# A change to a kernel

A Trainium2 kernel in raw Bass. Each change is traced through the code before it is run; then its result is given, and at the end why.

## The inputs

The reference program's inputs, by name, type and shape:

~~~text
x: float32 [1, 64, 256, 256]
L0_conv_pair: float32 [1, 256, 256, 128]
L0_conv_Wq: float32 [256, 256]
L0_conv_bq: float32 [256]
L0_conv_Wk: float32 [256, 256]
L0_conv_bk: float32 [256]
L0_conv_Wv: float32 [256, 256]
L0_conv_bv: float32 [256]
L0_conv_Wpb: float32 [128, 8]
L0_conv_bpb: float32 [8]
L0_conv_Wo: float32 [256, 256]
L0_conv_bo: float32 [256]
L0_conv_gamma: float32 [256]
L0_conv_beta: float32 [256]
L1_conv_z: float32 [1, 256, 33]
L1_conv_Xw1: float32 [33, 64]
L1_conv_Xb1: float32 [64]
L1_conv_Xw2: float32 [64, 64]
L1_conv_Xb2: float32 [64]
L1_conv_Xw3: float32 [64, 64]
L1_conv_Xb3: float32 [64]
L1_conv_Xwo: float32 [64, 64]
L1_conv_Xfreq: float32 [1, 64]
L1_conv_Yw1: float32 [33, 64]
L1_conv_Yb1: float32 [64]
L1_conv_Yw2: float32 [64, 64]
L1_conv_Yb2: float32 [64]
L1_conv_Yw3: float32 [64, 64]
L1_conv_Yb3: float32 [64]
L1_conv_Ywo: float32 [64, 64]
L1_conv_Yfreq: float32 [1, 64]
L1_conv_bias: float32 [64]
L2_conv_z: float32 [1, 256, 33]
L2_conv_Xw1: float32 [33, 64]
L2_conv_Xb1: float32 [64]
L2_conv_Xw2: float32 [64, 64]
L2_conv_Xb2: float32 [64]
L2_conv_Xw3: float32 [64, 64]
L2_conv_Xb3: float32 [64]
L2_conv_Xwo: float32 [64, 64]
L2_conv_Xfreq: float32 [1, 64]
L2_conv_Yw1: float32 [33, 64]
L2_conv_Yb1: float32 [64]
L2_conv_Yw2: float32 [64, 64]
L2_conv_Yb2: float32 [64]
L2_conv_Yw3: float32 [64, 64]
L2_conv_Yb3: float32 [64]
L2_conv_Ywo: float32 [64, 64]
L2_conv_Yfreq: float32 [1, 64]
L2_conv_bias: float32 [64]
L3_conv_z: float32 [1, 256, 33]
L3_conv_Xw1: float32 [33, 64]
L3_conv_Xb1: float32 [64]
L3_conv_Xw2: float32 [64, 64]
L3_conv_Xb2: float32 [64]
L3_conv_Xw3: float32 [64, 64]
L3_conv_Xb3: float32 [64]
L3_conv_Xwo: float32 [64, 64]
L3_conv_Xfreq: float32 [1, 64]
L3_conv_Yw1: float32 [33, 64]
L3_conv_Yb1: float32 [64]
L3_conv_Yw2: float32 [64, 64]
L3_conv_Yb2: float32 [64]
L3_conv_Yw3: float32 [64, 64]
L3_conv_Yb3: float32 [64]
L3_conv_Ywo: float32 [64, 64]
L3_conv_Yfreq: float32 [1, 64]
L3_conv_bias: float32 [64]
~~~

## The kernel

This version passes the check below. Parts that the changes do not touch are left out, as marked.

~~~python
import math
from contextlib import ExitStack
import concourse.bass as bass
from concourse import mybir
import numpy as np
L = 256
D = 256
P = 128
B = L // P
H = 8
HD = D // H
Q = H // 4
C_PAIR = 128
LAYERS = 3
HALF = 64
PAD = L + P
LN_EPS = 1e-5
ROUND = 1.5 * 2.0 ** 23
TWO_PI = (6.28125, 0.0019350051879882812, 3.019916e-07)
PI_BELOW = 3.1415925
PAIR_ROWS = 16
def build(nc, x, xT, pairT, w, wpb, bpb, bcol, brow, zT, w1, w2, fbias, decay, ident, cbias, out):
    fp32 = mybir.dt.float32
    f32r = mybir.dt.float32r
    ALU = mybir.AluOpType
    ACT = mybir.ActivationFunctionType
    N = x.shape[0]
    SCALE = 1.0 / math.sqrt(HD)
    filters_dram = nc.dram_tensor("filters_dram", (LAYERS, P, PAD), fp32, kind="Internal").ap()
    pb_dram = nc.dram_tensor("pb_dram", (H, L, L), fp32, kind="Internal").ap()
    with ExitStack() as ctx:
        def sb(name, shape, dtype=fp32):
            return ctx.enter_context(nc.sbuf_tensor(name, shape, dtype))
        def bank(name):
            return ctx.enter_context(nc.psum_tensor(name, [P, 512], fp32))
        def sem(name):
            return ctx.enter_context(nc.semaphore(name))
        W = sb("W", [P, 4, B, D])
        WS = sb("WS", [P, 4, 2, B, D], f32r)
# ... lines 40 to 58 left out
        PB = sb("PB", [P, H, B, L])
        XT = sb("XT", [P, B, L])
        XR = sb("XR", [P, B, D])
        XTS = sb("XTS", [P, 2, B, L], f32r)
        QK = sb("QK", [P, 2, Q, L])
        QKS = sb("QKS", [P, 4, Q, L], f32r)
        STACK = sb("STACK", [P, 4, 2, Q, L], f32r)
        V = sb("V", [P, B, D])
        PR = sb("PR", [P, H, B, L])
        PT = sb("PT", [P, H, B, L])
# ... lines 69 to 72 left out
        AO = sb("AO", [P, 2, Q, L], f32r)
        Y = sb("Y", [P, B, D])
# ... lines 75 to 79 left out
        X = sb("X", [P, B, D])
        U = sb("U", [P, L])
        US = sb("US", [P, 2, L], f32r)
        OUT = sb("OUT", [P, B, D])
        TP = sb("TP", [P, LAYERS, 2, L])
        TYS = sb("TYS", [P, LAYERS, 2, L], f32r)
        S_bank = [bank("S_bank0"), bank("S_bank1")]
        T_bank = [bank("T_bank0"), bank("T_bank1")]
        A_bank = [bank("A_bank0"), bank("A_bank1")]
        C_bank = [bank("C_bank0"), bank("C_bank1")]
        PAIR_BANKS = (T_bank, (A_bank[1], C_bank[1]))
# ... lines 91 to 110 left out
        k_done, k_ready = sem("k_done"), sem("k_ready")
        v_done, v_ready = sem("v_done"), sem("v_ready")
# ... lines 113 to 121 left out
        pt_even, pt_odd = sem("pt_even"), sem("pt_odd")
        av_done = sem("av_done")
        ao_high, ao_low = sem("ao_high"), sem("ao_low")
        wo_done = sem("wo_done")
        xr_biased = sem("xr_biased")
        res_done = sem("res_done")
# ... lines 128 to 135 left out
        def exists(channel):
            return not isinstance(channel, int) or 0 <= channel < N
        def over_channels(eng, step):
            for n in range(3):
                step(n)
            with eng.Fori(3, N - 2) as n:
                step(n)
            for n in range(N - 2, N + 2):
                step(n)
        def wait(eng, s, value):
            if not (isinstance(value, int) and value <= 0):
                eng.wait_ge(s, value)
        def wait_apart(eng, s, value, idle):
            if not (isinstance(value, int) and value <= 0):
                eng.wait_ge(s, value)
                eng.sem_inc(idle, 1)
        def toeplitz_product(psum, lhs, tile, signal):
            for m in range(B):
                cols = slice(m * L, (m + 1) * L)
                nc.tensor.matmul(psum[:, cols], lhs[:, 0, m * P:(m + 1) * P], tile[:, ::-1],
                                 start=True, stop=False)
                last = nc.tensor.matmul(psum[:, m * L + P:(m + 1) * L], lhs[:, 1, m * P:(m + 1) * P],
                                        tile[:, :P - 1:-1], start=False, stop=True)
            last.then_inc(signal, 1)
        def split_toeplitz_product(psum, layer, low_ready, signal):
            def wide(m, up, tp, start=False, stop=False):
                return nc.tensor.matmul(psum[:, m * L:(m + 1) * L], US[:, up, m * P:(m + 1) * P],
                                        TYS[:, layer, tp, ::-1], start=start, stop=stop)
            for m in range(B):
# ... lines 165 to 168 left out
                if m == 0:
                    nc.tensor.wait_ge(u_low, low_ready)
                last = wide(m, 1, 0, stop=True)
            last.then_inc(signal, 1)
        PARTS = ((1, 0), (0, 1), (0, 0))
        def project_T(psum, which, signal):
            for m in range(Q):
                for i, (wp, xp) in enumerate(PARTS):
                    for k in range(B):
                        last = nc.tensor.matmul(psum[:, m * L:(m + 1) * L], WS[:, which, wp, k, m * P:(m + 1) * P],
                                                XTS[:, xp, k, :], start=(i + k == 0),
                                                stop=(i + k == len(PARTS) + B - 2))
            last.then_inc(signal, 1)
        def stack(eng, k, c):
            wait(eng, s_done, 8 * (k - 1) + (2 * c + 2))
            eng.wait_ge(qks_step, 4 * k + 4)
            for g, parts in enumerate((slice(0, 3, 2), slice(1, 3, 1), slice(0, 4, 3), slice(1, 4, 2))):
                eng.dma_start(STACK[32 * g:32 * g + 32, c, :, :, :].bitcast(fp32),
                              QKS[32 * c:32 * c + 32, parts, :, :].bitcast(fp32)).then_inc(stack_loaded[c], 16)
        def load_toeplitz(eng, n, layer):
            src = bass.AP(tensor=filters_dram.tensor, offset=filters_dram.offset + n * PAD + layer * P * PAD,
                          ap=[[1, P], [HALF * PAD, 2], [1, L]])
            eng.dma_start(TP[:, layer, :, :], src).then_inc(toep_loaded[layer], 16)
        block = ctx.enter_context(nc.Block())
        @block.sync
        def _(sp):
            def load_pair(u, chunk):
                sp.dma_start(pair_sb[u][:, :], pairT[:, bass.ds(chunk * (PAIR_ROWS * L), PAIR_ROWS * L)])\
                    .then_inc(pair_loaded[u], 16)
            def load_xt(n):
                sp.dma_start(XT[:, :, :], xT[bass.ds(n, 1), :, :].rearrange("a (k p) l -> p (a k) l", p=P))\
                    .then_inc(xt_loaded, 16)
            def load_x(n):
                sp.dma_start(XR[:, :, :], x[bass.ds(n, 1), :, :].rearrange("a (b p) d -> p (a b) d", p=P))\
                    .then_inc(xr_loaded, 16)
# ... lines 204 to 211 left out
            for dst, src in ((bcol_sb, bcol), (ident_sb, ident), (cbias_sb, cbias)):
                sp.dma_start(dst[tuple(slice(None) for _ in src.shape)], src).then_inc(const_loaded, 16)
            sp.dma_start(brow_sb[:, :, :], bass.AP(tensor=brow.tensor, offset=brow.offset,
                                                   ap=[[0, P], [D, 3], [1, D]])).then_inc(const_loaded, 16)
            load_xt(0)
            load_x(0)
            def load_pairs(g):
                for u in range(2):
                    sp.wait_ge(pb_mm, 2 * g + (u + 1))
                    load_pair(u, 2 * g + (u + 2))
            def load_pb(b, first, rows, chunks):
                for u in range(2):
                    sp.wait_ge(pb_stored[u], 64 * (chunks // 2))
                src = bass.AP(tensor=pb_dram.tensor, offset=pb_dram.offset + (b * P + first) * L,
                              ap=[[L, rows], [L * L, H], [1, L]])
                sp.dma_start(PB[first:first + rows, :, b, :], src).then_inc(pb_loaded, 16)
            CHUNKS = L // PAIR_ROWS
# ... lines 229 to 244 left out
            def step(n):
                def next_toeplitz(layer):
                    if exists(n - 2) and exists(n - 1):
                        sp.wait_ge(c_done, 6 * (n - 2) + (2 * layer + 2))
                        load_toeplitz(sp, n - 1, layer)
                def next_stack(c):
                    if exists(n) and exists(n + 1):
                        stack(sp, n + 1, c)
                def next_xt():
                    if exists(n) and exists(n + 2):
                        sp.wait_ge(xts_ready, 2 * n + 4)
                        load_xt(n + 2)
                def next_x():
                    if exists(n - 1) and exists(n):
                        sp.wait_ge(res_done, n)
                        load_x(n)
                def store():
                    if exists(n - 2):
                        sp.wait_ge(x_ready, 3 * (n - 2) + 3)
                        sp.dma_start(out[bass.ds(n - 2, 1), :, :].rearrange("a (b p) d -> p (a b) d", p=P),
                                     OUT[:, :, :]).then_inc(out_stored, 16)
                next_xt()
                next_toeplitz(0)
                next_stack(0)
                next_toeplitz(1)
                next_stack(1)
                next_x()
                store()
                next_stack(2)
                next_stack(3)
                next_toeplitz(2)
            over_channels(sp, step)
            sp.wait_ge(out_stored, 16 * N)
        @block.tensor
        def _(pe):
            def filter_layer(stage):
                if stage:
                    pe.wait_ge(filt_sin, stage)
                for layer in range(LAYERS):
                    dst = S_bank[layer // 2][:, (layer % 2) * L:(layer % 2 + 1) * L]
                    for s in range(2):
                        rows = slice(HALF * s, HALF * (s + 1))
                        lhs = w1_sb[rows, layer, :] if stage == 0 else w2_sb[rows, stage - 1, layer, :]
                        rhs = zT_sb[rows, layer, :] if stage == 0 else hid[rows, layer, :]
                        last = nc.tensor.matmul(dst[rows, :], lhs, rhs, start=True, stop=True)
                last.then_inc(filt_mm, 1)
            def pair_chunk(g, first):
                for u in range(2):
                    pe.wait_ge(pair_loaded[u], 16 * g + 16)
                    if not first:
                        pe.wait_ge(pb_copied, 4 * g + (2 * u - 2))
                    for k in range(2):
                        for c in range(4):
                            run = 4 * k + c
                            last = nc.tensor.matmul(PAIR_BANKS[u][k][32 * c:32 * c + 32, :], wpb_sb[:, :],
                                                    pair_sb[u][:, 512 * run:512 * (run + 1)], start=True, stop=True)
                    last.then_inc(pb_mm, 1)
            pe.wait_ge(filt_loaded, 16 * 5)
            filter_layer(0)
# ... lines 304 to 310 left out
            project_T(C_bank[0], 0, q_done)
            project_T(A_bank[0], 1, k_done)
            def scores(n, h):
                if not exists(n):
                    return
                if h % 2 == 0:
                    pe.wait_ge(stack_loaded[h // 2], 64 * n + 64)
                if isinstance(n, int) and n == 0 and h == 0:
                    pe.wait_ge(filt_step, 1 + 3 * 9 + LAYERS)
                wait(pe, max_done, 16 * n + (2 * h - 2))
                for b in range(B):
                    last = nc.tensor.matmul(S_bank[h % 2][:, b * L:(b + 1) * L],
                                            STACK[:, h // 2, 0, h % 2, b * P:(b + 1) * P],
                                            STACK[:, h // 2, 1, h % 2, :], start=True, stop=True)
                last.then_inc(s_done, 1)
            def values(n):
                if not exists(n):
                    return
                pe.wait_ge(k_ready, 2 * n + 2)
                for t in range(B):
                    for i, (wp, xp) in enumerate(PARTS):
                        for k in range(B):
                            last = nc.tensor.matmul(A_bank[0][:, t * D:(t + 1) * D],
                                                    XTS[:, xp, k, t * P:(t + 1) * P], WS[:, 2, wp, k, :],
                                                    start=(i + k == 0), stop=(i + k == len(PARTS) + B - 2))
                last.then_inc(v_done, 1)
            def transposes(n, h):
                if not exists(n):
                    return
                pe.wait_ge(norm_done, 16 * n + (2 * h + 2))
                wait(pe, (pt_even, pt_odd)[h % 2], 4 * n + h // 2)
                for b in range(B):
                    for j in range(B):
                        last = nc.tensor.transpose(T_bank[h % 2][:, j * L + b * P:j * L + (b + 1) * P],
                                                   PR[:, h, b, j * P:(j + 1) * P], ident_sb[:, :])
                last.then_inc(t_done, 1)
            def attend(n, q):
                if not exists(n):
                    return
                pe.wait_ge(pt_even, 4 * n + (2 * q + 2))
                pe.wait_ge(pt_odd, 4 * n + (2 * q + 2))
                if q == 0:
                    pe.wait_ge(v_ready, n + 1)
                    wait(pe, res_done, n)
                else:
                    pe.wait_ge(ao_low, 2 * n + 1)
                for j in range(B):
                    for c in range(4):
                        h = 4 * q + c
                        last = nc.tensor.matmul(A_bank[1][32 * c:32 * c + 32, q * L:(q + 1) * L],
                                                V[:, j, HD * h:HD * (h + 1)], PT[:, h, j, :],
                                                start=(j == 0), stop=(j == B - 1))
                last.then_inc(av_done, 1)
            def project_out(n):
                if not exists(n):
                    return
                pe.wait_ge(ao_low, 2 * n + 2)
                for b in range(B):
                    for i, (wp, ap) in enumerate(PARTS):
                        for k in range(Q):
                            last = nc.tensor.matmul(A_bank[1][:, b * D:(b + 1) * D],
                                                    AO[:, ap, k, b * P:(b + 1) * P], WS[:, 3, wp, k, :],
                                                    start=(i + k == 0), stop=(i + k == len(PARTS) + Q - 2))
                last.then_inc(wo_done, 1)
            def next_q(k):
                if not exists(k):
                    return
                pe.wait_ge(xts_ready, 2 * k + 2)
                wait(pe, u_low, 3 * (k - 3) + 1)
                project_T(C_bank[0], 0, q_done)
            def next_k(k):
                if not exists(k):
                    return
                pe.wait_ge(v_ready, k)
                project_T(A_bank[0], 1, k_done)
            def conv(m, layer, side):
                if not exists(m):
                    return
                if side == 0:
                    pe.wait_ge(toep_loaded[layer], 16 * m + 16)
                    if layer == 0:
                        pe.wait_ge(x1_ready, 2 * m + 2)
                        wait(pe, u_low, 3 * m)
                    else:
                        pe.wait_ge(x_ready, 3 * m + layer)
                    if layer < 2:
                        last_q = 2 * m + 6 + 2 * layer
                        pe.wait_ge(q_ready, min(last_q, 2 * N) if isinstance(m, int) else last_q)
                    toeplitz_product(C_bank[0], X if layer else X1, TP[:, layer, 0, :], c_done)
                else:
                    pe.wait_ge(u_ready, 3 * m + (layer + 1))
                    if layer == 0:
                        wait(pe, x_ready, 3 * m)
                    pe.wait_ge(tys_step[layer], 2 * m + 2)
                    split_toeplitz_product(C_bank[1], layer, 3 * m + (layer + 1), c_done)
            values(0)
            next_q(1)
            with pe.Fori(4, L // PAIR_ROWS // 2) as g:
                pair_chunk(g, False)
            pe.wait_ge(pb_copied, 2 * (L // PAIR_ROWS))
            def step(n):
                early = isinstance(n, int) and n == 0
                scores(n, 0)
                if not early:
                    values(n)
                transposes(n - 1, 6)
                scores(n, 1)
                transposes(n - 1, 7)
                conv(n - 2, 0, 0)
                scores(n, 2)
                attend(n - 1, 1)
                scores(n, 3)
                if not early:
                    next_q(n + 1)
                conv(n - 2, 0, 1)
                scores(n, 4)
                transposes(n, 0)
                scores(n, 5)
                transposes(n, 1)
                conv(n - 2, 1, 0)
                next_k(n + 1)
                scores(n, 6)
                transposes(n, 2)
                conv(n - 2, 1, 1)
                scores(n, 7)
                transposes(n, 3)
                project_out(n - 1)
                conv(n - 2, 2, 0)
                transposes(n, 4)
                attend(n, 0)
                transposes(n, 5)
                conv(n - 2, 2, 1)
            over_channels(pe, step)
        @block.scalar
        def _(act):
            def sine(stage):
                act.wait_ge(filt_step, 1 + 9 * (stage + 1))
                nc.scalar.activation(hid[:, :, :], arg[:, :, :], ACT.Sin).then_inc(filt_sin, 1)
            def pair_chunk(g, first):
                for u in range(2):
                    act.wait_ge(pb_mm, 2 * g + (u + 1))
                    if not first:
                        act.wait_ge(pb_stored[u], 64 * g)
                    for k in range(2):
                        nc.scalar.activation(pb_stage[u][:, k, :], PAIR_BANKS[u][k][:, :], ACT.Identity,
                                             bias=bpb_sb[:, 0:1]).then_inc(pb_copied, 1)
                    act.wait_ge(pb_copied, 4 * g + (2 * u + 2))
                    for c in range(4):
                        dst = bass.AP(tensor=pb_dram.tensor,
                                      offset=pb_dram.offset + (2 * g + u) * (PAIR_ROWS * L) + c * 512,
                                      ap=[[L * L, H], [4 * 512, 2], [1, 512]])
                        act.dma_start(dst, pb_stage[u][32 * c:32 * c + H, :, :]).then_inc(pb_stored[u], 16)
            act.wait_ge(wpb_loaded, 32)
            for stage in range(3):
                sine(stage)
                pair_chunk(stage, stage == 0)
            act.wait_ge(filt_step, 1 + 3 * 9 + LAYERS)
            for layer in range(LAYERS):
                act.dma_start(filters_dram[layer], taps[:, layer, :]).then_inc(filt_stored, 16)
            act.wait_ge(const_loaded, 16 * 8)
            nc.scalar.mul(bq_scaled[:, :], bcol_sb[:, 0, :], SCALE).then_inc(bq_ready, 1)
            pair_chunk(3, False)
            def copy_q(n):
                act.wait_ge(q_done, n + 1)
                wait(act, qks_step, 4 * n - 2)
                for q in range(Q):
                    nc.scalar.activation(QK[:, 0, q, :], C_bank[0][:, q * L:(q + 1) * L], ACT.Identity,
                                         bias=bq_scaled[:, q:q + 1], scale=SCALE).then_inc(q_ready, 1)
            def copy_k(n):
                act.wait_ge(k_done, n + 1)
                wait(act, qks_step, 4 * n)
                for q in range(Q):
                    nc.scalar.activation(QK[:, 1, q, :], A_bank[0][:, q * L:(q + 1) * L], ACT.Identity,
                                         bias=bcol_sb[:, 1, q:q + 1]).then_inc(k_ready, 1)
            act.wait_ge(bq_ready, 1)
            copy_q(0)
            copy_k(0)
            pair_chunk(4, False)
            stack(act, 0, 0)
            stack(act, 0, 1)
            with act.Fori(5, L // PAIR_ROWS // 2) as g:
                pair_chunk(g, False)
            nc.scalar.activation(exp_first[:, :], bpb_sb[:, :], ACT.Exp)
            def exps(n, h):
                if not exists(n):
                    return
                for b in range(B):
                    act.wait_ge(max_done, 16 * n + (2 * h + b + 1))
                    nc.scalar.activation(PR[:, h, b, :], PR[:, h, b, :], ACT.Exp, bias=neg_max[:, h, b:b + 1],
                                         scale=-1.0, accum_out=row_sum[:, h, b:b + 1]).then_inc(exp_done, 1)
            def copy_v(n):
                if not exists(n):
                    return
                act.wait_ge(v_done, n + 1)
                wait(act, av_done, 2 * n)
                nc.scalar.copy(V[:, :, :], A_bank[0][:, :]).then_inc(v_ready, 1)
            def copy_pt(n, h):
                if not exists(n):
                    return
                act.wait_ge(t_done, 8 * n + (h + 1))
                nc.scalar.copy(PT[:, h, :, :], T_bank[h % 2][:, :]).then_inc((pt_even, pt_odd)[h % 2], 1)
            def copy_ao(n, q):
                if not exists(n):
                    return
                act.wait_ge(av_done, 2 * n + (q + 1))
                nc.scalar.activation(AO[:, 0, q, :], A_bank[1][:, q * L:(q + 1) * L], ACT.Identity,
                                     bias=bcol_sb[:, 2, q:q + 1]).then_inc(ao_high, 1)
            def copy_u(m, layer):
                if not exists(m):
                    return
                act.wait_ge(c_done, 6 * m + (2 * layer + 1))
                nc.scalar.copy(US[:, 0, :], C_bank[0][:, 0:L])
                nc.scalar.copy(U[:, :], C_bank[0][:, L:2 * L]).then_inc(u_ready, 1)
            def step(n):
                copy_pt(n - 1, 6)
                copy_u(n - 2, 0)
                exps(n, 0)
                exps(n, 1)
                exps(n, 2)
                copy_ao(n - 1, 1)
                if exists(n + 1):
                    copy_q(n + 1)
                copy_v(n)
                exps(n, 3)
                copy_pt(n, 0)
                copy_u(n - 2, 1)
                exps(n, 4)
                if exists(n + 1):
                    copy_k(n + 1)
                copy_pt(n, 2)
                exps(n, 5)
                exps(n, 6)
                copy_pt(n, 3)
                copy_u(n - 2, 2)
                copy_pt(n, 4)
                exps(n, 7)
                copy_ao(n, 0)
                copy_pt(n, 5)
            over_channels(act, step)
        @block.vector
        def _(dve):
            steps = [0]
            def chained(ins):
                steps[0] += 1
                ins.then_inc(filt_step, 1)
                dve.wait_ge(filt_step, steps[0])
            chained(nc.vector.memset(taps[:, :, :], 0.0))
            dve.wait_ge(filt_loaded, 16 * 5)
            for stage in range(3):
                dve.wait_ge(filt_mm, stage + 1)
                for layer in range(LAYERS):
                    chained(nc.vector.tensor_scalar(arg[:, layer, :],
# ... lines 563 to 571 left out
                chained(nc.vector.tensor_scalar(arg[:, :, :], arg[:, :, :], PI_BELOW, -PI_BELOW, ALU.min, ALU.max))
            dve.wait_ge(filt_mm, 4)
            for layer in range(LAYERS):
                chained(nc.vector.tensor_tensor(taps[:, layer, 0:L],
                                                S_bank[layer // 2][:, (layer % 2) * L:(layer % 2 + 1) * L],
                                                decay_sb[:, :], ALU.mult))
            dve.wait_ge(const_loaded, 16 * 8)
            flat = "p w k d -> p w (k d)"
            nc.vector.tensor_copy(WS[:, :, 0, :, :].rearrange(flat), W[:, :, :, :].rearrange(flat)).then_inc(ws_ready, 1)
            dve.wait_ge(ws_ready, 1)
            nc.vector.tensor_tensor(WS[:, :, 1, :, :].rearrange(flat), W[:, :, :, :].rearrange(flat),
                                    WS[:, :, 0, :, :].bitcast(fp32).rearrange(flat), ALU.subtract).then_inc(ws_ready, 1)
            flat_ql = "p q l -> p (q l)"
            def split_high(n, which, ready):
                if not exists(n):
                    return
                dve.wait_ge(ready, 2 * n + 2)
                if which == 0:
                    for c in range(4):
                        wait(dve, stack_loaded[c], 64 * n)
                nc.vector.tensor_copy(QKS[:, 2 * which, :, :].rearrange(flat_ql),
                                      QK[:, which, :, :].rearrange(flat_ql)).then_inc(qks_step, 1)
            def split_low(n, which):
                if not exists(n):
                    return
                dve.wait_ge(qks_step, 4 * n + (2 * which + 1))
                nc.vector.tensor_tensor(QKS[:, 2 * which + 1, :, :].rearrange(flat_ql),
                                        QK[:, which, :, :].rearrange(flat_ql),
                                        QKS[:, 2 * which, :, :].bitcast(fp32).rearrange(flat_ql),
                                        ALU.subtract).then_inc(qks_step, 1)
            split_high(0, 0, q_ready)
            split_low(0, 0)
            split_high(0, 1, k_ready)
            split_low(0, 1)
            dve.wait_ge(pb_loaded, 16 * 3)
            def next_image(m, layer):
                dve.wait_ge(c_done, 6 * m + (2 * layer + 2))
                if layer == LAYERS - 1:
                    wait(dve, out_stored, 16 * m)
                dst = OUT if layer == LAYERS - 1 else X
                nc.vector.scalar_tensor_tensor(dst[:, :, :].rearrange("p b d -> p (b d)"),
                                               (X if layer else X1)[:, :, :].rearrange("p b d -> p (b d)"),
                                               cbias_sb[:, layer, bass.ds(m, 1)], C_bank[1][:, :],
                                               ALU.mult, ALU.add).then_inc(x_ready, 1)
            def image(m, layer):
                if exists(m):
                    next_image(m, layer)
            def image_low(m, layer):
                if not exists(m):
                    return
                dve.wait_ge(u_ready, 3 * m + (layer + 1))
                nc.vector.tensor_tensor(US[:, 1, :], C_bank[0][:, 0:L], US[:, 0, :].bitcast(fp32), ALU.subtract)\
                    .then_inc(u_low, 1)
            def maxima(n, h):
                if not exists(n):
                    return
                wait_apart(dve, s_done, 8 * n + (h + 1), dve_idle)
                for b in range(B):
                    nc.vector.tensor_tensor_reduce(out=PR[:, h, b, :], in0=S_bank[h % 2][:, b * L:(b + 1) * L],
                                                   in1=PB[:, h, b, :], scale=-1.0, scalar=3.0e38, op0=ALU.add,
                                                   op1=ALU.min, accum_out=neg_max[:, h, b:b + 1])\
                        .then_inc(max_done, 1)
            def inverse(n, h):
                if not exists(n):
                    return
                dve.wait_ge(exp_done, 16 * n + (2 * h + 2))
                nc.vector.reciprocal(inv_sum[:, h, :], row_sum[:, h, :]).then_inc(inv_done, 1)
            def copy_pt(n, h):
                if not exists(n):
                    return
                dve.wait_ge(t_done, 8 * n + (h + 1))
                nc.vector.tensor_copy(PT[:, h, :, :].rearrange("p j i -> p (j i)"), T_bank[1][:, :])\
                    .then_inc(pt_odd, 1)
            def attention_low(n, q):
                if not exists(n):
                    return
                dve.wait_ge(ao_high, 2 * n + (q + 1))
                nc.vector.scalar_tensor_tensor(AO[:, 1, q, :], A_bank[1][:, q * L:(q + 1) * L],
                                               bcol_sb[:, 2, q:q + 1], AO[:, 0, q, :].bitcast(fp32),
                                               ALU.add, ALU.subtract).then_inc(ao_low, 1)
            def residual(n):
                if not exists(n):
                    return
                dve.wait_ge(wo_done, n + 1)
                dve.wait_ge(xr_biased, n + 1)
                wait(dve, x1_ready, 2 * n)
                nc.vector.tensor_tensor(Y[:, :, :].rearrange("p b d -> p (b d)"), A_bank[1][:, :],
                                        XR[:, :, :].rearrange("p b d -> p (b d)"), ALU.add).then_inc(res_done, 1)
            def statistics(n):
                if not exists(n):
                    return
                dve.wait_ge(res_done, n + 1)
                for b in range(B):
                    nc.vector.bn_stats(stats[:, b, :], Y[:, b, :]).then_inc(ln_step, 1)
            def centre(n):
                if not exists(n):
                    return
                wait_apart(dve, ln_step, 7 * n + 2, dve_idle)
                for b in range(B):
                    nc.vector.bn_aggr(mean_var[:, b, :], stats[:, b, :]).then_inc(ln_step, 1)
                dve.wait_ge(ln_step, 7 * n + 4)
                nc.vector.tensor_scalar_add(var_eps[:, :], mean_var[:, :, 1], LN_EPS).then_inc(ln_step, 1)
                for b in range(B):
                    nc.vector.scalar_tensor_tensor(Y[:, b, :], Y[:, b, :], mean_var[:, b, 0:1], brow_sb[:, 1, :],
                                                   ALU.subtract, ALU.mult).then_inc(ln_step, 1)
            def normalised(n):
                if not exists(n):
                    return
                dve.wait_ge(ln_step, 7 * n + 7)
                dve.wait_ge(rstd_ready, n + 1)
                wait(dve, x_ready, 3 * n - 2)
                for b in range(B):
                    nc.vector.scalar_tensor_tensor(X1[:, b, :], Y[:, b, :], rstd[:, b:b + 1], brow_sb[:, 2, :],
                                                   ALU.mult, ALU.add).then_inc(x1_ready, 1)
            def step(n):
                attention_low(n - 1, 0)
                maxima(n, 0)
                copy_pt(n - 1, 7)
                maxima(n, 1)
                image_low(n - 2, 0)
                inverse(n, 0)
                maxima(n, 2)
                inverse(n, 1)
                maxima(n, 3)
                image(n - 2, 0)
                split_high(n + 1, 0, q_ready)
                inverse(n, 2)
                maxima(n, 4)
                attention_low(n - 1, 1)
                copy_pt(n, 1)
                inverse(n, 3)
                image_low(n - 2, 1)
                maxima(n, 5)
                maxima(n, 6)
                split_low(n + 1, 0)
                image(n - 2, 1)
                inverse(n, 4)
                split_high(n + 1, 1, k_ready)
                split_low(n + 1, 1)
                residual(n - 1)
                inverse(n, 5)
                inverse(n, 6)
                statistics(n - 1)
                maxima(n, 7)
                image_low(n - 2, 2)
                centre(n - 1)
                inverse(n, 7)
                image(n - 2, 2)
                normalised(n - 1)
            over_channels(dve, step)
        @block.gpsimd
        def _(pool):
            nc.gpsimd.memset(minus_half[:, :], -0.5).then_inc(const_made, 1)
            pool.wait_ge(const_made, 1)
            pool.wait_ge(const_loaded, 16 * 8)
            def split_xt(n):
                wait_apart(pool, xt_loaded, 16 * n + 16, pool_idle)
                wait_apart(pool, v_done, n, pool_idle)
                nc.gpsimd.tensor_scalar(XTS[:, 0, :, :], XT[:, :, :], 1.0, 1.0, ALU.mult, ALU.mult)\
                    .then_inc(xts_ready, 1)
                pool.wait_ge(xts_ready, 2 * n + 1)
                nc.gpsimd.tensor_tensor(XTS[:, 1, :, :], XT[:, :, :], XTS[:, 0, :, :].bitcast(fp32), ALU.subtract)\
                    .then_inc(xts_ready, 1)
            def toeplitz_high(m, layer):
                if not exists(m):
                    return
                wait_apart(pool, toep_loaded[layer], 16 * m + 16, pool_idle)
                wait_apart(pool, c_done, 6 * (m - 1) + (2 * layer + 2), pool_idle)
                nc.gpsimd.tensor_scalar(TYS[:, layer, 0, :], TP[:, layer, 1, :], 1.0, 1.0, ALU.mult, ALU.mult)\
                    .then_inc(tys_step[layer], 1)
            def toeplitz_low(m, layer):
                if not exists(m):
                    return
                pool.wait_ge(tys_step[layer], 2 * m + 1)
                nc.gpsimd.tensor_tensor(TYS[:, layer, 1, :], TP[:, layer, 1, :],
                                        TYS[:, layer, 0, :].bitcast(fp32), ALU.subtract).then_inc(tys_step[layer], 1)
            split_xt(0)
            def normalise(n, h):
                if not exists(n):
                    return
                wait_apart(pool, inv_done, 8 * n + (h + 1), pool_idle)
                for b in range(B):
                    nc.gpsimd.tensor_scalar(PR[:, h, b, :], PR[:, h, b, :], inv_sum[:, h, b:b + 1], 1.0,
                                            ALU.mult, ALU.mult).then_inc(norm_done, 1)
            def bias_x(n):
                if not exists(n):
                    return
                pool.wait_ge(xr_loaded, 16 * n + 16)
                for b in range(B):
                    last = nc.gpsimd.tensor_tensor(XR[:, b, :], XR[:, b, :], brow_sb[:, 0, :], ALU.add)
                last.then_inc(xr_biased, 1)
            def deviation(n):
                if not exists(n):
                    return
                pool.wait_ge(ln_step, 7 * n + 5)
                nc.gpsimd.tensor_tensor(rstd[:, :], var_eps[:, :], minus_half[:, :], ALU.pow).then_inc(rstd_ready, 1)
            def step(n):
                normalise(n - 1, 7)
                if exists(n + 1):
                    split_xt(n + 1)
                toeplitz_high(n - 2, 1)
                normalise(n, 0)
                normalise(n, 1)
                toeplitz_low(n - 2, 1)
                normalise(n, 2)
                normalise(n, 3)
                bias_x(n - 1)
                toeplitz_high(n - 2, 2)
                toeplitz_high(n - 1, 0)
                normalise(n, 4)
                toeplitz_low(n - 2, 2)
                normalise(n, 5)
                toeplitz_low(n - 1, 0)
                normalise(n, 6)
                deviation(n - 1)
            over_channels(pool, step)
def kernel(**inputs):
    import concourse.bacc as bacc
    from concourse.bass_utils import run_bass_kernel_spmd as run
    a = {k: np.asarray(v) for k, v in inputs.items()}
    f32 = np.float32
    x = a["x"][0]
    n = x.shape[0]
    def on_partitions(blocks, width):
        t = np.zeros((P,) + width, f32)
        for s, per_layer in enumerate(blocks):
            for layer, arr in enumerate(per_layer):
                t[HALF * s:HALF * s + arr.shape[0], layer, :arr.shape[1]] = arr
        return t
    def filt(name):
        return [[a[f"L{layer}_conv_{s}{name}"] for layer in range(1, 4)] for s in "XY"]
    zT = on_partitions([[a[f"L{layer}_conv_z"][0, ::-1].T for layer in range(1, 4)]] * 2, (LAYERS, L))
    w1 = on_partitions(filt("w1"), (LAYERS, HALF))
    w2 = np.stack([on_partitions(filt(k), (LAYERS, HALF)) for k in ("w2", "w3", "wo")], 1)
    fbias = np.zeros((P, LAYERS, 4), f32)
    for k, name in enumerate(("b1", "b2", "b3", "freq")):
        for s, arrs in enumerate(filt(name)):
            for layer, arr in enumerate(arrs):
                fbias[HALF * s:HALF * (s + 1), layer, k] = arr.reshape(-1)
    t = np.linspace(0.0, 1.0, L).astype(f32)
    deltas = np.linspace(math.log(0.01) / 1.5, math.log(0.01) / 0.3, n).astype(f32)
    window = np.exp(-np.abs(deltas)[:, None].astype(np.float64) * t[None, ::-1]).astype(f32)
    decay = np.zeros((P, L), f32)
    decay[0:n] = window / (2 * L)
    decay[HALF:HALF + n] = window
    by_pair = np.arange(D).reshape(4, 2, HD).transpose(1, 0, 2).reshape(D)
    wpb = np.zeros((C_PAIR, 32), f32)
    wpb[:, :H] = a["L0_conv_Wpb"]
    bpb = np.zeros((4, 32), f32)
    bpb[:, :H] = a["L0_conv_bpb"]
    arrays = {
        "x": x,
        "xT": x.transpose(0, 2, 1),
        "pairT": a["L0_conv_pair"][0].transpose(2, 0, 1).reshape(C_PAIR, L * L),
        "w": np.stack([a["L0_conv_Wq"][:, by_pair], a["L0_conv_Wk"][:, by_pair], a["L0_conv_Wv"], a["L0_conv_Wo"]]),
        "wpb": wpb,
        "bpb": bpb.reshape(P, 1),
        "bcol": np.stack([b.reshape(Q, P).T for b in
                          (a["L0_conv_bq"][by_pair], a["L0_conv_bk"][by_pair], a["L0_conv_bv"])], 1),
        "brow": np.stack([a[f"L0_conv_{k}"] for k in ("bo", "gamma", "beta")]),
        "zT": zT, "w1": w1, "w2": w2, "fbias": fbias, "decay": decay,
        "ident": np.eye(P, dtype=f32),
        "cbias": np.broadcast_to(np.stack([a[f"L{layer}_conv_bias"] for layer in range(1, 4)]), (P, LAYERS, n)),
    }
    arrays = {f"in_{k}": np.ascontiguousarray(v) for k, v in arrays.items()}
    nc = bacc.Bacc("TRN2", target_bir_lowering=False, num_devices=1)
    args = [nc.dram_tensor(k, v.shape, mybir.dt.from_np(v.dtype), kind="ExternalInput").ap() for k, v in arrays.items()]
    args.append(nc.dram_tensor("out", (n, L, D), mybir.dt.float32, kind="ExternalOutput").ap())
    build(nc, *args)
    got = run(nc, [arrays], core_ids=[0])
    return got.results[0]["out"].reshape(1, n, L, D)
~~~

## The check

Each version is built for the chip and then run in the instruction-level simulator with its race detector on. The run must end, and the outputs must be finite and agree with the reference within bounds. A version can fail by a data race, a semaphore race, a deadlock, NaN or inf, wrong values, a read of memory that it has not written, or a refusal by the build. The simulator fills memory that was never written with NaN and refuses most reads of bytes that still belong to an earlier tile.

## Change 1, to the kernel above

~~~diff
--- before.py
+++ after.py
@@ -263,16 +263,16 @@
                         sp.wait_ge(x_ready, 3 * (n - 2) + 3)
                         sp.dma_start(out[bass.ds(n - 2, 1), :, :].rearrange("a (b p) d -> p (a b) d", p=P),
                                      OUT[:, :, :]).then_inc(out_stored, 16)
+                next_toeplitz(0)
+                next_x()
                 next_xt()
-                next_toeplitz(0)
                 next_stack(0)
                 next_toeplitz(1)
+                next_toeplitz(2)
                 next_stack(1)
-                next_x()
-                store()
                 next_stack(2)
                 next_stack(3)
-                next_toeplitz(2)
+                store()
             over_channels(sp, step)
             sp.wait_ge(out_stored, 16 * N)
         @block.tensor
@@ -344,22 +344,20 @@
                         last = nc.tensor.transpose(T_bank[h % 2][:, j * L + b * P:j * L + (b + 1) * P],
                                                    PR[:, h, b, j * P:(j + 1) * P], ident_sb[:, :])
                 last.then_inc(t_done, 1)
-            def attend(n, q):
-                if not exists(n):
-                    return
-                pe.wait_ge(pt_even, 4 * n + (2 * q + 2))
-                pe.wait_ge(pt_odd, 4 * n + (2 * q + 2))
-                if q == 0:
-                    pe.wait_ge(v_ready, n + 1)
-                    wait(pe, res_done, n)
-                else:
-                    pe.wait_ge(ao_low, 2 * n + 1)
-                for j in range(B):
-                    for c in range(4):
-                        h = 4 * q + c
-                        last = nc.tensor.matmul(A_bank[1][32 * c:32 * c + 32, q * L:(q + 1) * L],
-                                                V[:, j, HD * h:HD * (h + 1)], PT[:, h, j, :],
-                                                start=(j == 0), stop=(j == B - 1))
+            def attend(n):
+                if not exists(n):
+                    return
+                pe.wait_ge(pt_even, 4 * n + 4)
+                pe.wait_ge(pt_odd, 4 * n + 4)
+                pe.wait_ge(v_ready, n + 1)
+                wait(pe, res_done, n)
+                for q in range(Q):
+                    for j in range(B):
+                        for c in range(4):
+                            h = 4 * q + c
+                            last = nc.tensor.matmul(A_bank[1][32 * c:32 * c + 32, q * L:(q + 1) * L],
+                                                    V[:, j, HD * h:HD * (h + 1)], PT[:, h, j, :],
+                                                    start=(j == 0), stop=(j == B - 1))
                 last.then_inc(av_done, 1)
             def project_out(n):
                 if not exists(n):
@@ -410,34 +408,33 @@
             pe.wait_ge(pb_copied, 2 * (L // PAIR_ROWS))
             def step(n):
                 early = isinstance(n, int) and n == 0
-                scores(n, 0)
                 if not early:
                     values(n)
+                scores(n, 0)
                 transposes(n - 1, 6)
+                transposes(n - 1, 7)
                 scores(n, 1)
-                transposes(n - 1, 7)
                 conv(n - 2, 0, 0)
+                attend(n - 1)
                 scores(n, 2)
-                attend(n - 1, 1)
                 scores(n, 3)
                 if not early:
                     next_q(n + 1)
+                scores(n, 4)
                 conv(n - 2, 0, 1)
-                scores(n, 4)
+                next_k(n + 1)
+                scores(n, 5)
                 transposes(n, 0)
-                scores(n, 5)
+                conv(n - 2, 1, 0)
+                scores(n, 6)
                 transposes(n, 1)
-                conv(n - 2, 1, 0)
-                next_k(n + 1)
-                scores(n, 6)
+                project_out(n - 1)
+                conv(n - 2, 1, 1)
                 transposes(n, 2)
-                conv(n - 2, 1, 1)
+                transposes(n, 3)
                 scores(n, 7)
-                transposes(n, 3)
-                project_out(n - 1)
                 conv(n - 2, 2, 0)
                 transposes(n, 4)
-                attend(n, 0)
                 transposes(n, 5)
                 conv(n - 2, 2, 1)
             over_channels(pe, step)
@@ -502,7 +499,7 @@
                 if not exists(n):
                     return
                 act.wait_ge(v_done, n + 1)
-                wait(act, av_done, 2 * n)
+                wait(act, av_done, n)
                 nc.scalar.copy(V[:, :, :], A_bank[0][:, :]).then_inc(v_ready, 1)
             def copy_pt(n, h):
                 if not exists(n):
@@ -512,7 +509,7 @@
             def copy_ao(n, q):
                 if not exists(n):
                     return
-                act.wait_ge(av_done, 2 * n + (q + 1))
+                act.wait_ge(av_done, n + 1)
                 nc.scalar.activation(AO[:, 0, q, :], A_bank[1][:, q * L:(q + 1) * L], ACT.Identity,
                                      bias=bcol_sb[:, 2, q:q + 1]).then_inc(ao_high, 1)
             def copy_u(m, layer):
@@ -526,26 +523,26 @@
                 copy_u(n - 2, 0)
                 exps(n, 0)
                 exps(n, 1)
-                exps(n, 2)
+                copy_ao(n - 1, 0)
+                copy_v(n)
                 copy_ao(n - 1, 1)
                 if exists(n + 1):
                     copy_q(n + 1)
-                copy_v(n)
+                exps(n, 2)
                 exps(n, 3)
-                copy_pt(n, 0)
-                copy_u(n - 2, 1)
                 exps(n, 4)
                 if exists(n + 1):
                     copy_k(n + 1)
-                copy_pt(n, 2)
+                copy_u(n - 2, 1)
+                copy_pt(n, 0)
                 exps(n, 5)
                 exps(n, 6)
+                copy_pt(n, 2)
                 copy_pt(n, 3)
                 copy_u(n - 2, 2)
                 copy_pt(n, 4)
+                copy_pt(n, 5)
                 exps(n, 7)
-                copy_ao(n, 0)
-                copy_pt(n, 5)
             over_channels(act, step)
         @block.vector
         def _(dve):
@@ -684,51 +681,52 @@
                     nc.vector.scalar_tensor_tensor(X1[:, b, :], Y[:, b, :], rstd[:, b:b + 1], brow_sb[:, 2, :],
                                                    ALU.mult, ALU.add).then_inc(x1_ready, 1)
             def step(n):
-                attention_low(n - 1, 0)
+                copy_pt(n - 1, 7)
                 maxima(n, 0)
-                copy_pt(n - 1, 7)
                 maxima(n, 1)
                 image_low(n - 2, 0)
+                maxima(n, 2)
+                maxima(n, 3)
+                maxima(n, 4)
                 inverse(n, 0)
-                maxima(n, 2)
                 inverse(n, 1)
-                maxima(n, 3)
                 image(n - 2, 0)
+                attention_low(n - 1, 0)
+                attention_low(n - 1, 1)
+                inverse(n, 2)
                 split_high(n + 1, 0, q_ready)
-                inverse(n, 2)
-                maxima(n, 4)
-                attention_low(n - 1, 1)
+                maxima(n, 5)
+                inverse(n, 3)
+                split_low(n + 1, 0)
+                maxima(n, 6)
+                image_low(n - 2, 1)
+                split_high(n + 1, 1, k_ready)
+                inverse(n, 4)
                 copy_pt(n, 1)
-                inverse(n, 3)
-                image_low(n - 2, 1)
-                maxima(n, 5)
-                maxima(n, 6)
-                split_low(n + 1, 0)
+                residual(n - 1)
                 image(n - 2, 1)
-                inverse(n, 4)
-                split_high(n + 1, 1, k_ready)
+                inverse(n, 5)
+                statistics(n - 1)
                 split_low(n + 1, 1)
-                residual(n - 1)
-                inverse(n, 5)
+                maxima(n, 7)
                 inverse(n, 6)
-                statistics(n - 1)
-                maxima(n, 7)
                 image_low(n - 2, 2)
                 centre(n - 1)
                 inverse(n, 7)
+                normalised(n - 1)
                 image(n - 2, 2)
-                normalised(n - 1)
             over_channels(dve, step)
         @block.gpsimd
         def _(pool):
             nc.gpsimd.memset(minus_half[:, :], -0.5).then_inc(const_made, 1)
             pool.wait_ge(const_made, 1)
             pool.wait_ge(const_loaded, 16 * 8)
-            def split_xt(n):
+            def split_xt_high(n):
                 wait_apart(pool, xt_loaded, 16 * n + 16, pool_idle)
                 wait_apart(pool, v_done, n, pool_idle)
                 nc.gpsimd.tensor_scalar(XTS[:, 0, :, :], XT[:, :, :], 1.0, 1.0, ALU.mult, ALU.mult)\
                     .then_inc(xts_ready, 1)
+            def split_xt_low(n):
                 pool.wait_ge(xts_ready, 2 * n + 1)
                 nc.gpsimd.tensor_tensor(XTS[:, 1, :, :], XT[:, :, :], XTS[:, 0, :, :].bitcast(fp32), ALU.subtract)\
                     .then_inc(xts_ready, 1)
@@ -745,7 +743,8 @@
                 pool.wait_ge(tys_step[layer], 2 * m + 1)
                 nc.gpsimd.tensor_tensor(TYS[:, layer, 1, :], TP[:, layer, 1, :],
                                         TYS[:, layer, 0, :].bitcast(fp32), ALU.subtract).then_inc(tys_step[layer], 1)
-            split_xt(0)
+            split_xt_high(0)
+            split_xt_low(0)
             def normalise(n, h):
                 if not exists(n):
                     return
@@ -768,21 +767,23 @@
             def step(n):
                 normalise(n - 1, 7)
                 if exists(n + 1):
-                    split_xt(n + 1)
+                    split_xt_high(n + 1)
                 toeplitz_high(n - 2, 1)
+                if exists(n + 1):
+                    split_xt_low(n + 1)
                 normalise(n, 0)
                 normalise(n, 1)
                 toeplitz_low(n - 2, 1)
+                bias_x(n - 1)
                 normalise(n, 2)
                 normalise(n, 3)
-                bias_x(n - 1)
+                normalise(n, 4)
                 toeplitz_high(n - 2, 2)
+                normalise(n, 5)
+                toeplitz_low(n - 2, 2)
                 toeplitz_high(n - 1, 0)
-                normalise(n, 4)
-                toeplitz_low(n - 2, 2)
-                normalise(n, 5)
+                normalise(n, 6)
                 toeplitz_low(n - 1, 0)
-                normalise(n, 6)
                 deviation(n - 1)
             over_channels(pool, step)
 def kernel(**inputs):
~~~

### Trace

1. The diff, hunk by hunk.
 - SP `step`: order is now toeplitz(0), x, xt, stack(0), toeplitz(1), toeplitz(2), stack(1..3), store. Touches TP, XR, XT, STACK, OUT.
 - PE `attend(n)`: both q halves in one call, one `av_done` per channel, `ao_low` wait dropped. Touches A_bank[1], PT, V.
 - PE `step`: values first, transposes 7 before scores 1, next_k before scores 5, project_out before conv(1,1), one attend.
 - ACT: `copy_v` waits `av_done` n, `copy_ao` waits n+1; both copy_ao now fall in step n for channel n-1.
 - DVE `step`: copy_pt 7 first, both attention_low calls adjacent, copy_pt(n,1) later, normalised before image(2).
 - Pool: split_xt becomes high and low halves; toeplitz, bias_x and normalise are reordered.

2. `av_done` counts. Does each wait match the new unit? `last.then_inc(av_done, 1)` stands after the q loop, so attend(m) brings it to m+1. `copy_ao(m,q)` waits m+1. `copy_v(n)` waits n, which is attend(n-1), the last reader of V. At n=0 the wait is skipped. The only waits on it are these two, and both were changed.

3. A_bank[1] writes. In step 5, attend(4) waits `res_done` 4, so residual(3) has read the bank. `project_out(4)` waits `ao_low` 10, after both halves were copied and subtracted. Residual(4) waits `wo_done` 5. The accumulation groups of q=0 are complete before the `start` of q=1 clears the bank's bits, so no partial sum is lost. AO was last read by project_out(3), ahead of attend(4) on PE.

4. Dropped wait in attend: `pe.wait_ge(ao_low, 2 * n + 1)`. It kept the q=1 writes off the bank while ACT and DVE read q=0. Now no reader starts before the single `av_done`, so write against read is closed. What about the two readers? `attention_low(4,0)` waits only `ao_high` 9, given by copy_ao(4,0). ACT then runs copy_v(5) and copy_ao(4,1). DVE can therefore read columns 0:256 while ACT reads 256:512 of the same bank. The old code ordered these through `ao_low`. No bytes are written here, but the Trainium skill (PSUM page) says two engines reading one bank and quadrant together collide on silicon. DVE reaches attention_low only after image(n-2,0), which typically puts it later, but at n=1 no image exists. This is an unordered read pair; whether the race detector counts two reads is not settled by the printed lines.

5. PT and T_bank. attend(n-1) waits `pt_even` and `pt_odd` 4n, i.e. copy_pt of heads 6 and 7. PT of head 0 is rewritten only after transposes(n,0), which PE issues after attend(n-1). `pt_odd` comes from DVE, ACT, ACT, DVE for heads 1, 3, 5, 7; transposes(n,3) waits 4n+1, so increments stay in sequence.

6. Could late copy_pt(n,1) deadlock? transposes(n,3) now precedes scores 7. DVE before copy_pt(n,1) needs scores 6, copy_u(n-2,1), copy_k(n+1) and exps 4. PE has already issued scores 6, conv(n-2,1,0) and next_k. ACT reaches copy_k after exps 4 and copy_u next. Nothing needs scores 7, so the cycle does not form.

7. The front of the step. copy_v(n) needs attend(n-1), which needs copy_pt 6 and 7. transposes(n-1,7) needs normalise(n-1,7), fed by exps(n-1,7) after copy_pt(n-1,5); all come from step n-1. copy_u(n-2,0) needs conv(n-2,0,0), ahead of attend. next_k waits `v_ready` n+1, given by copy_v(n) before exps(n,2). next_q(n+1) waits `xts_ready` 2n+4: Pool needs values(n), now first on PE, and toeplitz_high(n-2,1), whose load is from SP step n-1. Closed.

8. The middle. transposes(n,0) needs inverse(n,0), behind maxima 4; scores 4 waits only maxima 2 and scores 5 only maxima 3. conv(n-2,1,0) needs image(n-2,0), fed by conv(n-2,0,1) earlier on PE, and `q_ready` 2n+4 from copy_q(n+1), which precedes exps(n,2). project_out(n-1) needs both attention_low calls, which follow image(n-2,0). Residual also needs bias_x(n-1), which is behind normalise(n,1), and inverse(n,1) precedes it on DVE. No wait points forward.

9. The tail. conv(n-2,1,1) follows project_out; image(n-2,1) follows residual; neither needs the other backwards. copy_pt 4 and 5 come before exps 7, and need normalise 4 and 5, whose inverses precede maxima 7. Normalised(n-1) before image(n-2,2) waits `x_ready` 3n-5+... checked: 3(n-1)-2 = 3(n-2)+1, given by image(n-2,0). It needs deviation(n-1), behind toeplitz_high(n-1,0), whose load is the first SP item of step n. The store follows image(n-2,2) and comes last on SP.

10. SP moves. `load_x(n)` waits `res_done` n; residual(n-1) needs loads only from SP step n-1. toeplitz(2) waits c_done 6(n-2)+6, the end of PE step n; stack(1..3) for n+1 are wanted only in step n+1. With n=5: toeplitz(2) waits 24, conv(3,2,1) gives 24 without any later SP load. For n=1, toeplitz is skipped and `load_x(1)` waits 1. At n=N, x, xt and stack are skipped and toeplitz loads N-1.

11. Buffers. C_bank[0]: next_q waits `u_low` 3(n-2)+1; conv(1,0) waits copy_q; conv(2,0) waits x_ready, whose chain passes `u_low` (partly left out: split_toeplitz_product, but its wait is printed). C_bank[1]: each later conv follows an `x_ready` wait. PR of heads 6 and 7: maxima(n,6) waits scores(n,6), after transposes(n-1,6) and (n-1,7). row_sum, inv_sum and neg_max follow that chain. X1 is overwritten only after image(n-2,0) read it.

12. Pool split. High writes XTS part 0 after `v_done` n+1; low waits `xts_ready` 2n+3 for channel n+1, and XT is reloaded only at 2n+4. The interposed toeplitz_high touches only TYS and TP. Counts stay two per channel. QKS order high, low, high, low is preserved on DVE, so `qks_step` thresholds keep their meaning.

13. Weighing. No cycle, miscount or overwritten byte was found. The riskiest new access is attention_low(n-1,0) beside copy_ao(n-1,1) in A_bank[1]: `ao_high` guards its AO bytes, and the single `av_done` keeps PE's write away, but the two reads stay unordered. If the detector counts read pairs in a bank, it fails as a bank conflict. The likelier forecast is a pass, with that reservation.

Verdict before the run: it passes the check (chance of passing: 66 in 100).

### Result

The version failed with a data race.

~~~text
PsumBankConflict: PSUM bank conflict (core 0): DVE READ(A_bank1) and the earlier Activation READ(A_bank1) both use PSUM bank 5, partitions 0-31, and nothing orders them: the earlier instruction is Activation instruction #150 and engine DVE is only synchronized with Activation instructions through #148.
Prior Instruction I-2107 : ACT Activation wait:S[av_done]>=1 out=[dt.float32r@AO_set+256:[[1024, 128], [1, 256]]] in=[dt.float32@A_bank1_set+256:[[512, 128], [1, 256]], dt.float32@bcol_sb_set+5:[[6, 128], [1, 1]], 1, 0] func=ActivationFunctionType.Identity  update:S[ao_high]++1
Current Instruction I-2686 : DVE TensorScalarPtr wait:S[ao_high]>=1 out=[dt.float32r@AO_set+512:[[1024, 128], [1, 256]]] in=[dt.float32@A_bank1_set:[[512, 128], [1, 256]], dt.float32@bcol_sb_set+4:[[6, 128], [1, 1]], dt.float32@AO_set:[[1024, 128], [1, 256]]] op0=AluOpType.add reverse0=False op1=AluOpType.subtract reverse1=False apply_transpose=False is_tensor_scalar_addr=False is_scalar_tensor_tensor=True is_tensor_tensor_scan=False negate_second_output=False  update:S[ao_low]++1
~~~

## Trying a fix

Step 4 of the trace found this fault: with q=0, DVE I-2686 waits `ao_high` 1 and reads `A_bank1`, while ACT I-2107 reads columns 256 onward for q=1. The repair must make `attention_low` wait for both `copy_ao` increments of the channel.

~~~diff
--- before.py
+++ after.py
@@ -643,5 +643,5 @@
                 if not exists(n):
                     return
-                dve.wait_ge(ao_high, 2 * n + (q + 1))
+                dve.wait_ge(ao_high, 2 * n + 2)
                 nc.vector.scalar_tensor_tensor(AO[:, 1, q, :], A_bank[1][:, q * L:(q + 1) * L],
                                                bcol_sb[:, 2, q:q + 1], AO[:, 0, q, :].bitcast(fp32),
~~~

Both `attention_low` calls now follow both ACT reads of `A_bank[1]`; the next `copy_ao` waits through `attend` and `res_done`, so the reverse order holds. The second call already waited for this count immediately after the first, so no new cycle or count arises. The merged `attend` and the step orders stay. The remaining risk is a second fault hidden later in the reordered steps or resting on omitted lines, which keeps the chance short of certain. Chance of passing: 86 in 100.

The patched version passed the check.

The run confirms that the wait for `2 * n + 2` removes the conflict and that no second fault showed; the patched version was not run on a chip. It cures the fault and gives up the overlap of `attention_low(n, 0)` with `copy_v(n + 1)` and `copy_ao(n, 1)`. "The repair must" is too strong: `copy_ao(n, 1)` could instead wait for `ao_low` 2n+1 on ACT, which was not tried.

## Why change 1 failed

The deciding rule is in the Trainium skill's PSUM page: two engines in one bank and quadrant conflict, reads and disjoint columns included. The kernel before the change kept it: `pe.wait_ge(ao_low, 2 * n + 1)` held back `attend(n, 1)`, and `copy_ao(n, 1)` waited for `av_done` 2n+2. The page measured errors and wrong data on trn2 when such reads overlap. This kernel on a chip: not run.

The trace in hindsight. Step 4 reached the exact pair, even n=1, then left it open: "whether the race detector counts two reads is not settled by the printed lines". The check's failure list names a data race but not a bank conflict, and only the result shows that a `PsumBankConflict` is counted as one. The PSUM page that the step cites, however, already says "reads against reads included". `ao_high` 2n+1 against the second copy's 2n+2 shows that DVE does not wait for the second copy, and with the `ao_low` wait dropped and a single `av_done` for both copies nothing orders the pair, on every channel.

Step 4's remark that DVE "typically" arrives later is a timing guess and no order. "No bytes are written here" does not matter under a bank rule.

Step 13 again left the pair open and still forecast a pass. It should have ranked the pair as the deciding fault. Step 7's "all come from step n-1" is loose: `exps(n-1, 7)` and `copy_pt(n-1, 5)` do, but `normalise(n - 1, 7)` and `transposes(n - 1, 7)` stand in step n, near its front, so its conclusion holds. The deadlock and count checks in steps 2 and 5 to 10 agree with the pass of the patched version, which differs from the failing one only in the `ao_high` threshold.

To carry over. When two phases that write halves of one PSUM bank are merged under one semaphore increment, list the readers on ACT and DVE and check that each ACT and DVE pair that shares a 32-partition quadrant of the bank is ordered, reads of disjoint columns included. A removed wait on PE may have been what kept those two readers apart.
